# A change to a kernel

A Trainium2 kernel in raw Bass. Each change is traced through the code before it is run; then its result is given, and at the end why.

## The inputs

The reference program's inputs, by name, type and shape:

~~~text
L0_attn_inp: float32 [1, 1024, 256]
L0_attn_rms_w: float32 [256]
L0_attn_w_qkv: float32 [256, 6144]
L0_attn_k_pos: float32 [32, 64, 64]
L0_attn_v_pos: float32 [32, 64, 64]
L0_attn_kc_w: float32 [32, 64, 64, 64]
L0_attn_kc_b: float32 [32, 64]
L0_attn_vc_w: float32 [32, 64, 64, 64]
L0_attn_vc_b: float32 [32, 64]
L0_attn_mem_kv: float32 [2, 32, 4, 64]
L0_attn_w_comb: float32 [256, 96]
L0_attn_b_comb: float32 [96]
L0_attn_w_out: float32 [2048, 256]
L0_ffn_w1: float32 [1024, 256]
L0_ffn_b1: float32 [1024]
L0_ffn_w2: float32 [256, 1024]
L0_ffn_b2: float32 [256]
~~~

## The kernel

This version passes the check below. Parts that the changes do not touch are left out, as marked.

~~~python
from contextlib import ExitStack
import concourse.bass as bass
from concourse import mybir
F32 = mybir.dt.float32
F32R = mybir.dt.float32r
ALU = mybir.AluOpType
ACT = mybir.ActivationFunctionType
AX = mybir.AxisListType
P = 128
S, DIM, H, DH = 1024, 256, 32, 64
W = 128
KW = W + 64
CBS = 64
NB = S // CBS
T = S // P
KT = DIM // P
NP = H // 2
DFF = 1024
FT = DFF // P
SCALE = DH ** -0.5
NEG = -1e30
LN_EPS, RMS_EPS, Q_EPS = 1e-5, 1.1920929e-07, 1e-8
WARM = 18
ROUND = 1.5 * 2 ** 23
PRO_ITEMS = ([f"xr{j}" for j in range(4)] + ["k0", "k1", "v0", "v1", "q0", "q1", "g0", "g1"]
             + [f"xn{j}" for j in range(4)] + ["t0", "t1"])
FFN_ITEMS = [f"h{g}_{f}" for g in range(2) for f in range(FT)]
FFN_OUT = [f"f{g}_{j}" for g in range(2) for j in range(2)]
ORDER = PRO_ITEMS + [x for g in range(2) for x in FFN_ITEMS[g * FT:(g + 1) * FT] + FFN_OUT[g * 2:g * 2 + 2]]
RING0 = len(ORDER)
PAIR_ITEMS = ["k0", "k1", "v0", "v1", "q0", "q1", "t0", "t1", "c0", "c1", "y0", "y1", "y2", "y3"]
LAST_ITEMS = ["c0", "c1", "y0", "y1", "y2", "y3"]
RING_PER_PAIR = len(PAIR_ITEMS)
assert RING0 % 2 == 0 and all(int(x[-1]) % 2 == n % 2 for n, x in enumerate(ORDER))
def layer(nc, inp, rms_w, proj_d, pos_d, conv_d, bias_d, w_comb, b_comb, w_out, w1_d, b1, w2_d, b2, out):
    with ExitStack() as ctx:
        def sb(name, shape, dtype=F32, at=ctx):
            return at.enter_context(nc.sbuf_tensor(name, shape, dtype))
        def sem(name):
            return ctx.enter_context(nc.semaphore(name))
# ... lines 41 to 73 left out
        turned_o = sb("turned_o", [P, 2, 2, 4 * P])
# ... lines 75 to 119 left out
        bank = [ctx.enter_context(nc.psum_tensor(f"bank{n}", [P, 512], F32)) for n in range(8)]
        ring, p_conv, p_sim, p_pt, p_o = bank[0:2], bank[2], bank[3:5], [bank[5], bank[7]], bank[6]
# ... lines 122 to 131 left out
        consts = sem("consts")
# ... lines 133 to 140 left out
        emptied = [sem(f"ring_emptied{n}") for n in range(2)]
# ... lines 142 to 150 left out
        r_ready, p_ready, pt_done, pt_evac = sem("r_ready"), sem("p_ready"), sem("pt_done"), sem("pt_evac")
        pv_done, o_evac = sem("pv_done"), sem("o_evac")
        comp_done = sem("comp_done")
        step_begun, split_begun = sem("step_begun"), sem("split_begun")
        stored = sem("stored")
        FREE_EXP, FREE_PT, FREE_PV, FREE_BANK = 4, 4, 2, 1
        def wait_filled(eng, k):
            eng.wait_ge(filled[k % 2], k // 2 + 1)
        def pro(name):
            return ORDER.index(name)
        class Pair:
            def __init__(self, i, s):
                self.i, self.s, self.p = i, s, i * 2 + s
                self.nxt = None if s == -1 else (1 - s)
                self.nxt_use = i + s
            def ordinal(self, name, items=PAIR_ITEMS):
                return self.p * (RING_PER_PAIR // 2) + (RING0 // 2 + items.index(name) // 2 + 1)
        def ring_wait_free(pe, b, ordinal):
            pe.wait_ge(emptied[b], ordinal - 1)
        block = ctx.enter_context(nc.Block())
        @block.sync
        def _(sp):
            def load_proj(q, s):
                sp.dma_start(proj_w[s][:], proj_d[bass.ds(q, 1)].rearrange("a c k j n -> (a c) k j n")).then_inc(proj_in[s], 16)
            def load_conv(q, s):
                src = conv_d[bass.ds(q, 1)].rearrange("a c t n -> (a c) t n")
                for m in range(4):
                    sp.dma_start(conv_w[s][:, 16 * m:16 * m + 16], src[:, 16 * m:16 * m + 16]).then_inc(conv_in[s], 16)
            def load_bias(q, s):
                sp.dma_start(conv_b[s][0:64], bias_d[bass.ds(q, 1)].rearrange("a r n -> (a r) n")).then_inc(bias_in[s], 16)
            def load_outw(q, s):
                sp.dma_start(out_w[s][:], w_out[bass.ds(q * P, P)]).then_inc(outw_in[s], 16)
            for g in range(4):
                sp.dma_start(acc[:, 2 * g:2 * g + 2], inp[0, 256 * g:256 * g + 256].rearrange("(b p) c -> p b c", p=P)).then_inc(x_in[g], 16)
            sp.dma_start(rms_c[:], rms_w.rearrange("(k p) -> p k", p=P), allow_slow_non_contiguous=True).then_inc(rms_in, 16)
            load_proj(0, 0)
            sp.dma_start(pos_T[:], pos_d).then_inc(pos_in, 16)
            sp.dma_start(w1_s, w1_d).then_inc(w12_in, 16)
            sp.dma_start(w2_s, w2_d).then_inc(w12_in, 16)
            sp.dma_start(b1_c[:], b1.rearrange("(f p) -> p f", p=P), allow_slow_non_contiguous=True).then_inc(small_in, 16)
            sp.dma_start(b2_r[:], b2.partition_broadcast(P)).then_inc(small_in, 16)
            sp.dma_start(bc_r[:], b_comb.partition_broadcast(P)).then_inc(small_in, 16)
            sp.dma_start(wcomb[:], w_comb.rearrange("(k p) n -> p k n", p=P)).then_inc(small_in, 16)
            load_conv(0, 0)
            sp.wait_ge(consts, 1)
            load_bias(0, 0)
            load_outw(0, 0)
            load_proj(1, 1)
            load_bias(1, 1)
            load_outw(1, 1)
            sp.wait_ge(filled[1], pro("f1_1") // 2 + 1)
            load_conv(1, 1)
            def pair(i, s):
                p = i * 2 + s
                sp.wait_ge(filled[1], p * (RING_PER_PAIR // 2) + (RING0 // 2 - 4))
                load_proj(p + 2, s)
                sp.wait_ge(conv_evac, p + 1)
                load_conv(p + 2, s)
                load_bias(p + 2, s)
                sp.wait_ge(filled[1], p * (RING_PER_PAIR // 2) + (RING0 // 2 + RING_PER_PAIR // 2))
                load_outw(p + 2, s)
# ... lines 212 to 214 left out
            for m in range(4):
                sp.wait_ge(emptied[m % 2], (NP - 1) * (RING_PER_PAIR // 2) + (RING0 // 2 + LAST_ITEMS.index(f"y{m}") // 2 + 1))
                sp.dma_start(out[0, 256 * m:256 * m + 256].rearrange("(b p) c -> p b c", p=P),
                             acc[:, 2 * m:2 * m + 2]).then_inc(stored, 16)
            sp.wait_ge(stored, 64)
        @block.gpsimd
        def _(pool):
            n = [0]
            def link(ins):
                n[0] += 1
                ins.then_inc(pch, 1)
                pool.wait_ge(pch, n[0])
# ... lines 227 to 235 left out
            def split_weights(slot, use, q):
                split_high(slot, use, 0)
                split_high(slot, use, 1)
                split_low(slot, q, 0)
                split_low(slot, q, 1)
            def split_high(slot, use, kt):
                if kt == 0:
                    pool.wait_ge(proj_in[slot], (use + 1) * 16)
                    pool.sem_inc(split_begun, 1)
                pool.tensor_copy(out=pw_h[:, kt], in_=proj_w[slot][:, kt]).then_inc(w_split, 1)
            def split_low(slot, q, kt):
                pool.wait_ge(w_split, q * 4 + (kt + 2))
                pool.tensor_tensor(out=pw_l[:, kt], in0=proj_w[slot][:, kt], in1=pw_h[:, kt], op=ALU.subtract).then_inc(w_split, 1)
                if kt == KT - 1:
                    pool.wait_ge(w_split, q * 4 + 4)
# ... lines 251 to 274 left out
            link(pool.tensor_copy(out=cv_bd[:], in_=cv_f[:]))
            pool.tensor_copy(out=pc_T[:].rearrange("p (b n) -> p b n", b=T), in_=cv_f[:].unsqueeze(1).broadcast_to([P, T, P])).then_inc(consts, 1)
            pool.wait_ge(xr_T_ready, 4)
            for b in range(2):
                pool.wait_ge(emptied[b], pro(f"xr{2 + b}") // 2 + 1)
            for kt in range(KT):
                pool.tensor_tensor(out=xr_l[:, kt, 512:1024], in0=xr_T[:, kt, 512:1024], in1=xr_h[:, kt, 512:1024],
# ... lines 282 to 287 left out
            def build(q, slot, kv):
                for h in range(2):
                    r = slice(64 * h, 64 * h + 64)
                    src = (k_T[slot] if kv == 0 else v_T)[r, 0:512].rearrange("p (n t) -> p t n", t=CBS)
                    pos = pos_T[r, bass.ds(q, 1), kv].rearrange("p a t -> p (a t)").unsqueeze(2).broadcast_to([64, CBS, NB // 2])
                    c = 32 * kv + 16 * h
                    pool.tensor_tensor(out=kvb[r, :, c:c + NB // 2], in0=src, in1=pos, op=ALU.add).then_inc(bd_ready, 1)
                    pool.wait_ge(bd_ready, q * 4 + (2 * kv + h + 1))
            pool.wait_ge(emptied[0], pro("v0") // 2 + 1)
            pool.wait_ge(pos_in, 16)
            build(0, 0, 0)
# ... lines 299 to 304 left out
            pool.wait_ge(b2_added, 4)
            pool.wait_ge(filled[1], pro("q1") // 2 + 1)
            split_weights(1, 0, 1)
            for b in range(2):
                pool.wait_ge(filled[b], pro(f"h1_{FT - 2 + b}") // 2 + 1)
            link(pool.memset(prob_pad[:, 0:64], 0.0))
            link(pool.memset(prob[:, :, :, KW:], 0.0))
            def pair(i, s, prep, split):
                pr = Pair(i, s)
                def scale(b):
                    lo = 0 if b else 64
                    pool.wait_ge(r_ready, pr.p * T + (b + 1))
                    pool.tensor_tensor(out=prob[:, b % 4, :, lo:KW], in0=prob[:, b % 4, :, lo:KW],
                                       in1=rloc[:, b].unsqueeze(2).broadcast_to([P, 2, KW - lo]), op=ALU.mult).then_inc(p_ready, 1)
                scale(0)
                scale(1)
                scale(2)
                scale(3)
                if split:
                    pool.wait_ge(filled[1], pr.ordinal("q1"))
                    pool.wait_ge(pc_ready, pr.p + 1)
                    split_high(s, i + 1, 0)
                    split_high(s, i + 1, 1)
                scale(4)
                scale(5)
                if split:
                    split_low(s, pr.p + 2, 0)
                    split_low(s, pr.p + 2, 1)
                scale(6)
                scale(7)
# ... lines 335 to 340 left out
        def _(pe):
            def item_pro(name, fn):
                k = pro(name)
                if k >= 2:
                    pe.wait_ge(emptied[k % 2], k // 2)
                fn(ring[k % 2]).then_inc(filled[k % 2], 1)
            def tr4(blocks):
                def f(ps):
                    for j, a in enumerate(blocks):
                        w = a.shape[0]
                        last = pe.transpose(ps[:, j * w:(j + 1) * w], a, ident[0:w, 0:w])
                    return last
                return f
            def project(j, half):
                def f(ps):
                    parts = [(w, x, kt) for kt in range(KT) for w, x in ((pw_h, xr_h), (pw_l, xr_h), (pw_h, xr_l))]
                    for n, (w, x, kt) in enumerate(parts):
                        last = pe.matmul(ps[:], w[:, kt, j, :], x[:, kt, half * 512:half * 512 + 512],
                                         start=(n == 0), stop=(n == len(parts) - 1))
                    return last
                return f
            def v_back():
                for j in range(T):
                    for h in range(2):
                        d = slice(64 * h, 64 * h + 64)
                        last = pe.transpose(ring[h][:, 64 * j:64 * j + 64], v_T[d, j * P:(j + 1) * P], ident[d, d])
                        if j == T - 1:
                            last.then_inc(filled[h], 1)
            def conv(slot, t0, t1):
                for t in range(t0, t1):
                    for kv in range(2):
                        g = 64 * (t % 2) + 32 * kv
                        last = pe.matmul(p_conv[g:g + 32, 0:64], kvb[:, t, 32 * kv:32 * kv + 32],
                                         conv_w[slot][:, t, 64 * kv:64 * kv + 64],
                                         start=(t < 2), stop=(t >= CBS - 2), skip_group_check=True,
                                         tile_position=(0, g))
                return last
            pe.wait_ge(consts, 2)
            for _ in range(WARM):
                pe.matmul(p_pt[1][:, 0:P], ident[:], ident[:], start=True, stop=True)
# ... lines 381 to 391 left out
            pe.wait_ge(wsum, 2)
            pe.matmul(p_pt[1][:, 0:2], ones[:], wstat[:, 0:2], start=True, stop=True).then_inc(wtot, 1)
            for half in range(2):
                item_pro(f"q{half}", project(0, half))
            pe.wait_ge(small_in, 64)
            for g in range(2):
                def f(ps, g=g):
                    for j in range(4):
                        for kt in range(KT):
                            last = pe.matmul(ps[:, j * 96:(j + 1) * 96], xr_T[:, kt, (4 * g + j) * P:(4 * g + j + 1) * P],
                                             wcomb[:, kt], start=(kt == 0), stop=(kt == KT - 1))
                    return last
# ... lines 404 to 413 left out
            for b in range(2):
                pe.wait_ge(emptied[b], pro(f"t{b}") // 2)
            v_back()
            conv(0, 48, CBS).then_inc(conv_done, 1)
            pe.wait_ge(wt_ready, 1)
            for g in range(2):
                for ft in range(FT):
                    def f(ps, g=g, ft=ft):
                        for kt in range(KT):
                            for x in (xn_h, xn_l):
                                last = pe.matmul(ps[:], w1_T[:, kt, ft * P:(ft + 1) * P], x[:, kt, g * 512:g * 512 + 512],
                                                 start=(kt == 0 and x is xn_h), stop=(kt == KT - 1 and x is xn_l))
                        return last
                    item_pro(f"h{g}_{ft}", f)
                for j in range(2):
                    def f(ps, g=g, j=j):
                        for m in range(2):
                            for ft in range(FT):
                                if g == j == m == ft == 0:
                                    pe.wait_ge(wt_ready, 2)
                                if j == m == 0:
                                    pe.wait_ge(g_split, FT * g + ft + 1)
                                for x in (g_h, g_l):
                                    last = pe.matmul(ps[:, m * DIM:(m + 1) * DIM], x[:, ft, (2 * j + m) * P:(2 * j + m + 1) * P],
                                                     w2_T[:, ft], start=(ft == 0 and x is g_h), stop=(ft == FT - 1 and x is g_l))
                        return last
                    item_pro(f"f{g}_{j}", f)
            def sims(p, s, step):
                if p + step:
                    pe.wait_ge(sim_read, p * T + 2 * step)
                for b in (2 * step, 2 * step + 1):
                    for sub in range(2):
                        q = b * P + 64 * sub
                        for h in range(2):
                            r = slice(64 * h, 64 * h + 64)
                            keys = k_T[s][r, q - W:q + 64] if b else k_T[s][r, 0:P]
                            if b + sub == 0:
                                keys = k_T[s][r, 0:64].unsqueeze(1).broadcast_to([64, 2, 64])
                            to = p_sim[h][64 * sub:64 * sub + 64, (b % 2) * 256 + (0 if b else 64):(b % 2) * 256 + KW]
                            if b + sub == 0:
                                to = to.rearrange("p (a n) -> p a n", a=2)
                            last = pe.matmul(to, q_T[s][r, q:q + 64], keys, start=True, stop=True, skip_group_check=True)
                    last.then_inc(sim_done, 1)
            def pair(i, s, prep):
                pr = Pair(i, s)
                p, nx = pr.p, pr.nxt
                def item(name, fn):
                    b = int(name[1]) % 2
                    ring_wait_free(pe, b, pr.ordinal(name, PAIR_ITEMS if prep else LAST_ITEMS))
                    fn(ring[b]).then_inc(filled[b], 1)
                def turn_probs(step):
                    pe.wait_ge(pt_evac, p * T + (2 * step + FREE_BANK))
                    for b in (2 * step, 2 * step + 1):
                        pe.wait_ge(p_ready, p * T + (b + 1))
                        for h in range(2):
                            for c in range(0 if b else 1, 2):
                                for sub in range(2):
                                    q = slice(64 * sub, 64 * sub + 64)
                                    n = 256 * c + 128 * (b % 2) + 64 * h
                                    f = ((b % 4) * 2 + h) * 256 + 64 * (1 - sub) + W * c
                                    last = pe.transpose(p_pt[sub][:, n:n + 64], prob_pad[q, f:f + P], ident[q, q])
                        last.then_inc(pt_done, 1)
                def pv(step):
                    if step == 0:
                        pe.wait_ge(o_evac, p * 2 + FREE_BANK)
                    pe.wait_ge(pt_evac, p * T + (2 * step + 2 + FREE_BANK))
                    for b in (2 * step, 2 * step + 1):
                        for c in range(0 if b else 1, 2):
                            for h in range(2):
                                last = pe.matmul(p_o[64 * h:64 * h + 64, (b % 4) * P:(b % 4 + 1) * P].rearrange("p (s n) -> p s n", s=2),
                                                 v_tok[s][:, b - 1 + c, 64 * h:64 * h + 64], prob_T[:, :, c, b % 2, h],
                                                 start=(b == 0), stop=True, skip_group_check=True)
                        last.then_inc(pv_done, 1)
                def comp_turn():
                    pe.wait_ge(pc_ready, p + 1)
                    for b in range(2):
                        ring_wait_free(pe, b, pr.ordinal(f"c{b}", PAIR_ITEMS if prep else LAST_ITEMS))
                    for j in range(T):
                        for sub in range(2):
                            q = slice(64 * sub, 64 * sub + 64)
                            last = pe.transpose(ring[sub][0:96, 64 * j:64 * j + 64],
                                                c_p[q, j].rearrange("p a n -> p (a n)").bitcast(F32), ident[q, q])
                            if j == T - 1:
                                last.then_inc(filled[sub], 1)
                def comp_out(half):
                    if half == 0:
                        for b in range(2):
                            pe.wait_ge(emptied[b], pr.ordinal(f"c{b}", PAIR_ITEMS if prep else LAST_ITEMS))
                    else:
                        pe.wait_ge(o_evac, p * 2 + (1 + FREE_BANK))
                    pe.matmul(p_o[:].rearrange("p (b s n) -> p b s n", b=4, s=2), cv_bd[:],
                              pc_T[:].rearrange("p (s b n) -> p b s n", s=2, b=T)[:, 4 * half:4 * half + 4],
                              start=(half == 1), stop=(half == 0), skip_group_check=True).then_inc(comp_done, 1)
                def y(j):
                    half = j // 2
                    def f(ps):
                        for m in range(2):
                            c = (2 * (j % 2) + m) * P
                            last = pe.matmul(ps[:, m * DIM:(m + 1) * DIM], o_T[:, half, c:c + P], out_w[s][:], start=True, stop=True)
                        return last
                    pe.wait_ge(o_evac, p * 2 + (half + 1 + FREE_BANK))
                    pe.wait_ge(outw_in[s], (i + 1) * 16)
                    item(f"y{j}", f)
                pe.wait_ge(conv_evac, p + 1)
                for h in range(2):
                    pe.matmul(ck_ps[64 * h:64 * h + 64, 16 * h:16 * h + 16], conv_s[:], sel[:, 16 * h:16 * h + 16],
                              start=True, stop=True, skip_group_check=True)
                pe.matmul(cv_ps, sel_v[:].rearrange("p a b -> p (a b)"), conv_s[:], start=True, stop=True,
                          skip_group_check=True).then_inc(sel_done, 1)
                if prep:
                    pe.wait_ge(w_split, p * 4 + 8)
                    item("k0", project(1, 0))
                    item("k1", project(1, 1))
                pe.wait_ge(ckcv, p + 1)
                for g in range(4):
                    last = pe.matmul(cst_ps[32 * g:32 * g + 32], ck_bd[:], q_T[s][:, g * 256:(g + 1) * 256],
                                     start=True, stop=True, skip_group_check=True)
                last.then_inc(csT_done, 1)
                sims(p, s, 1)
                pe.wait_ge(csT_evac, p + 1)
                for j in range(2):
                    last = pe.transpose(p_conv[:, 256 + j * P:256 + (j + 1) * P], cs_T[:, j * P:(j + 1) * P], ident[:])
                last.then_inc(csim_done, 1)
                if prep:
                    item("v0", project(2, 0))
                    item("v1", project(2, 1))
                turn_probs(0)
                if prep:
                    item("q0", project(0, 0))
                    item("q1", project(0, 1))
                sims(p, s, 2)
                if prep:
                    pe.wait_ge(bd2_ready, p * 8 + 12)
                    pe.wait_ge(conv_in[nx], (pr.nxt_use + 1) * 64)
                    pe.wait_ge(csim_read, p + 1)
                    conv(nx, 0, 16)
                    for half in range(2):
                        pe.wait_ge(emptied[half], pr.ordinal(f"v{half}"))
                        ring_wait_free(pe, half, pr.ordinal(f"t{half}"))
                    v_back()
                turn_probs(1)
                pv(0)
                sims(p, s, 3)
                comp_turn()
                if prep:
                    conv(nx, 16, 32)
                pv(1)
                comp_out(0)
                turn_probs(2)
                if prep:
                    conv(nx, 32, 48)
                comp_out(1)
                pv(2)
                y(0)
                y(1)
                turn_probs(3)
                if prep:
                    conv(nx, 48, CBS).then_inc(conv_done, 1)
                pv(3)
                if prep:
                    sims(p + 1, nx, 0)
                y(2)
                y(3)
            pe.wait_ge(consts, 4)
            for b in range(2):
                pe.wait_ge(emptied[b], pro(f"q{b}") // 2 + 1)
            sims(0, 0, 0)
            for i in range(NP // 2 - 1):
                pair(i, 0, True)
                pair(i, 1, True)
            pair(NP // 2 - 1, 0, True)
            pair(NP // 2 - 1, 1, False)
        @block.scalar
        def _(act):
            def item_pro(name):
                k = pro(name)
                assert k % 2 == 0
                act.wait_ge(filled[0], k // 2 + 1)
                return ring[0]
            def take(name, slot, ps):
                if name == "k0":
                    return act.copy(k_T[slot][:, 0:512], ps[:])
                if name == "v0":
                    return act.copy(v_T[:, 0:512], ps[:])
                if name == "q0":
                    return act.mul(q_T[slot][:, 0:512], ps[:], SCALE)
                if name == "t0":
                    return act.copy(v_tok[slot][:, :, 0:64], ps[:].rearrange("p (b n) -> p b n", b=T))
                return act.copy(pc_T[0:96, 0:512], ps[0:96, :])
            def load_table(func):
                act.activation(unused[:, 0:1], unused[:, 1:2], func)
            act.wait_ge(consts, 1)
            load_table(ACT.Sqrt)
            for r in range(2):
# ... lines 608 to 610 left out
            for kt in range(KT):
                ps = item_pro(f"xr{2 * kt}")
                act.activation(xr_T[:, kt, 0:512], ps[:], ACT.Copy, scale=rms_c[:, kt:kt + 1]).then_inc(xr_T_ready, 1)
                act.activation(xr_h[:, kt, 0:512], ps[:], ACT.Copy, scale=rms_c[:, kt:kt + 1]).then_inc(emptied[0], 1)
            def abs_sums(n, w_s):
                act.wait_ge(w12_in, 32)
                for half in range(2):
                    part = w_s[:, half:half + 1] if n == 0 else w_s[:, 4 * half:4 * half + 4]
                    if n + half:
                        act.wait_ge(wabs, 2 * n + half)
                    act.activation(w_abs.rearrange("p (a b) -> p a b", a=part.shape[1]), part, ACT.Abs,
                                   accum_out=wstat[:, 4 + 2 * n + half:5 + 2 * n + half]).then_inc(wabs, 1)
            act.wait_ge(consts, 3)
            abs_sums(0, w1_s)
            take("k0", 0, item_pro("k0")).then_inc(emptied[0], 1)
            abs_sums(1, w2_s)
            take("v0", 0, item_pro("v0")).then_inc(emptied[0], 1)
            take("q0", 0, item_pro("q0")).then_inc(emptied[0], 1)
            ps = item_pro("g0")
            act.copy(sig[:, 0:4].rearrange("p b n -> p (b n)"), ps[:, 0:384]).then_inc(emptied[0], 1)
            load_table(ACT.Gelu)
            for kt in range(KT):
                for half in range(2):
                    wait_filled(act, pro(f"xn{2 * kt + half}"))
                    act.copy(xn_h[:, kt, 512 * half:512 * half + 512], ring[half][:]).then_inc(xn_h_ready, 1)
            take("t0", 0, item_pro("t0")).then_inc(emptied[0], 1)
            for n_w, (w_T, w_s) in enumerate(((w1_T, w1_s), (w2_T, w2_s))):
                act.wait_ge(wq_ready, n_w + 1)
                if n_w == 0:
                    act.wait_ge(filled[1], pro("xn3") // 2 + 1)
                else:
                    act.wait_ge(filled[1], pro("g1") // 2 + 1)
                act.activation(w_T[:], w_s, ACT.Copy, bias=-ROUND).then_inc(wt_ready, 1)
            act.wait_ge(small_in, 64)
            act.wait_ge(bd_ready, 4)
            for g in range(2):
                for ft in range(FT):
                    k = pro(f"h{g}_{ft}")
                    n = FT * g + ft
                    wait_filled(act, k)
                    if n >= 4:
                        act.wait_ge(g_split, n - 3)
                    act.activation(g_f[ft % 4], ring[k % 2][:], ACT.Gelu, bias=b1_c[:, ft:ft + 1]).then_inc(emptied[k % 2], 1)
                    if ft % 2 == 0:
                        act.wait_ge(emptied[0], k // 2 + 1)
                        act.copy(g_h[:, ft], g_f[ft % 4]).then_inc(gh_ready, 1)
                if g == 0:
# ... lines 658 to 662 left out
                    load_table(ACT.Gelu)
            def exps(p, b):
                lo = 0 if b else 64
                act.wait_ge(sim_read, p * T + (b + 1))
                act.wait_ge(pt_done, p * T + (b + 1))
                for h in range(2):
                    act.activation(prob[:, b % 4, h, lo:KW], s_neg[:, b % 2, h, lo:KW], ACT.Exp, bias=ncol[:, b, h:h + 1],
                                   scale=-1.0, accum_out=lsum[:, b, h:h + 1]).then_inc(exp_done, 1)
            def pair(i, s, prep):
                pr = Pair(i, s)
                p = pr.p
                def evac(name):
                    act.wait_ge(filled[0], pr.ordinal(name, PAIR_ITEMS if prep else LAST_ITEMS))
                    take(name, s if name == "c0" else pr.nxt, ring[0]).then_inc(emptied[0], 1)
                def turned(step):
                    act.wait_ge(pt_done, p * T + (2 * step + 2 + FREE_PT))
                    act.wait_ge(pv_done, p * T + (2 * step + FREE_PV))
                    lo = 0 if step else 128
                    for sub in range(2):
                        act.copy(turned_o[:, 0, sub, lo:], p_pt[sub][:, lo:]).then_inc(pt_evac, 1)
                def built(n):
                    act.wait_ge(bd2_ready, p * 8 + (2 * n + 4))
                def second_half(name):
                    act.wait_ge(filled[1], pr.ordinal(name))
                    if name == "k1":
                        built(2)
                        last = act.copy(k_T[pr.nxt][:, 512:1024], ring[1][:])
                    elif name == "v1":
                        built(4)
                        last = act.copy(v_T[:, 512:1024], ring[1][:])
                    else:
                        last = act.mul(q_T[pr.nxt][:, 512:1024], ring[1][:], SCALE)
                    last.then_inc(emptied[1], 1)
                if prep:
                    built(1)
                    evac("k0")
                act.wait_ge(csT_done, p + 1)
                act.copy(cs_T[:], cst_ps).then_inc(csT_evac, 1)
                if prep:
                    second_half("k1")
                exps(p, 2)
                exps(p, 3)
                if prep:
                    built(3)
                    evac("v0")
                    second_half("v1")
                turned(0)
                if prep:
                    evac("q0")
                act.wait_ge(cs_ready, p + 1)
                act.activation(c_e[:], c_s[:], ACT.Exp).then_inc(ce_ready, 1)
                if prep:
                    second_half("q1")
                    evac("t0")
                exps(p, 4)
                exps(p, 5)
                turned(1)
                evac("c0")
                exps(p, 6)
                exps(p, 7)
                turned(2)
                turned(3)
                if prep:
                    exps(p + 1, 0)
                    exps(p + 1, 1)
            act.wait_ge(consts, 4)
            exps(0, 0)
            exps(0, 1)
            for i in range(NP // 2 - 1):
                load_table(ACT.Exp)
                pair(i, 0, True)
                pair(i, 1, True)
            pair(NP // 2 - 1, 0, True)
            pair(NP // 2 - 1, 1, False)
        @block.vector
        def _(dve):
            n = [0]
            def link(ins):
                n[0] += 1
                ins.then_inc(dch, 1)
                dve.wait_ge(dch, n[0])
            def item_pro(name):
                k = pro(name)
                dve.wait_ge(filled[k % 2], k // 2 + 1)
                return ring[k % 2]
# ... lines 748 to 767 left out
            def take(name, slot, ps):
                if name == "k1":
                    return dve.tensor_copy(k_T[slot][:, 512:1024], ps[:])
                if name == "v1":
                    return dve.tensor_copy(v_T[:, 512:1024], ps[:])
                if name == "q1":
                    return dve.tensor_scalar(q_T[slot][:, 512:1024], ps[:], SCALE, None, ALU.mult)
                if name == "t1":
                    return dve.tensor_copy(v_tok[slot][:, :, 64:128], ps[:].rearrange("p (b n) -> p b n", b=T))
                return dve.tensor_copy(pc_T[0:96, 512:1024], ps[0:96, :])
            def build(q, kv, half, ps):
                for h in range(2):
                    r = slice(64 * h, 64 * h + 64)
                    pos = pos_T[r, q, kv].unsqueeze(2).broadcast_to([64, CBS, NB // 2])
                    c = 32 * kv + 16 * h + NB // 2 * half
                    dve.tensor_tensor(out=kvb[r, :, c:c + NB // 2], in0=ps[r, :].rearrange("p (n t) -> p t n", t=CBS),
                                      in1=pos, op=ALU.add).then_inc(bd2_ready, 1)
            dve.wait_ge(rms_in, 16)
            for kt in range(KT):
                ps = item_pro(f"xr{2 * kt + 1}")
                dve.tensor_scalar(xr_T[:, kt, 512:1024], ps[:], rms_c[:, kt:kt + 1], None, ALU.mult).then_inc(xr_T_ready, 1)
                dve.tensor_scalar(xr_h[:, kt, 512:1024], ps[:], rms_c[:, kt:kt + 1], None, ALU.mult).then_inc(emptied[1], 1)
            dve.wait_ge(xr_T_ready, 4)
            for b in range(2):
                dve.wait_ge(emptied[b], pro(f"xr{2 + b}") // 2 + 1)
            for kt in range(KT):
                dve.tensor_tensor(out=xr_l[:, kt, 0:512], in0=xr_T[:, kt, 0:512], in1=xr_h[:, kt, 0:512],
                                  op=ALU.subtract).then_inc(x_split[0], 1)
            for b in range(T):
                dve.tensor_scalar(xc[:, b], acc[:, b], mv[:, b, 0:1], stat[:, 6, b:b + 1], ALU.subtract, ALU.mult).then_inc(xn_ready, 1)
            dve.wait_ge(consts, 3)
            dve.wait_ge(pos_in, 16)
            def prep0(name):
                ps = item_pro(name)
                if name in ("k1", "v1"):
                    build(0, int(name == "v1"), 1, ps)
                take(name, 0, ps).then_inc(emptied[1], 1)
            prep0("k1")
            dve.wait_ge(wabs, 4)
# ... lines 807 to 815 left out
            ps = item_pro("g1")
            dve.tensor_copy(sig[:, 4:8].rearrange("p b n -> p (b n)"), ps[:, 0:384]).then_inc(emptied[1], 1)
            def ternary(n_w, w_s):
                dve.wait_ge(wscale, 1)
                link(dve.tensor_scalar(w_s, w_s, wstat[:, 8 + n_w:9 + n_w], 1.0, ALU.mult, ALU.min))
                dve.tensor_scalar(w_s, w_s, -1.0, ROUND, ALU.max, ALU.add).then_inc(wq_ready, 1)
            ternary(0, w1_s)
            for kt in range(KT):
                for half in range(2):
                    ps = item_pro(f"xn{2 * kt + half}")
                    c = slice(512 * half, 512 * half + 512)
                    dve.wait_ge(xn_h_ready, 2 * kt + half + 1)
                    dve.tensor_tensor(out=xn_l[:, kt, c], in0=ps[:], in1=xn_h[:, kt, c], op=ALU.subtract).then_inc(emptied[half], 1)
            prep0("t1")
            ternary(1, w2_s)
            for b in range(2):
                dve.wait_ge(emptied[b], pro(f"g{b}") // 2 + 1)
            dve.tensor_tensor(out=sig[:], in0=sig[:], in1=bc_r[:].unsqueeze(1).broadcast_to([P, T, 3 * H]), op=ALU.add).then_inc(glog, 1)
            def conv_out(q, slot, use):
                dve.wait_ge(conv_done, q + 1)
                dve.wait_ge(bias_in[slot], (use + 1) * 16)
                dve.tensor_tensor(out=conv_s[:], in0=p_conv[:, 0:64], in1=conv_b[slot][:], op=ALU.add).then_inc(conv_evac, 1)
            conv_out(0, 0, 0)
            dve.wait_ge(b2_added, 4)
            for g in range(2):
                for ft in range(FT):
                    n_h = FT * g + ft
                    dve.wait_ge(emptied[ft % 2], pro(f"h{g}_{ft}") // 2 + 1)
                    if ft % 2:
                        link(dve.tensor_copy(g_h[:, ft], g_f[ft % 4]))
                    else:
                        dve.wait_ge(gh_ready, n_h // 2 + 1)
                    dve.tensor_tensor(out=g_l[:, ft], in0=g_f[ft % 4], in1=g_h[:, ft], op=ALU.subtract).then_inc(g_split, 1)
                if g == 0:
                    dve.wait_ge(gexp, 2)
                    link(dve.reciprocal(sig[:, 0:4], sig[:, 0:4]))
                for j in range(2):
                    ps = item_pro(f"f{g}_{j}")
                    a = acc[:, 4 * g + 2 * j:4 * g + 2 * j + 2].rearrange("p b c -> p (b c)")
                    dve.tensor_tensor(out=a, in0=a, in1=ps[:], op=ALU.add).then_inc(emptied[pro(f"f{g}_{j}") % 2], 1)
                if g == 0:
                    link(dve.reciprocal(sig[:, 4:8], sig[:, 4:8]))
                    sg = sig[:].rearrange("p b (q h k) -> p q b h k", h=2, k=3)
                    dve.tensor_tensor(out=gate[:, :, 0], in0=sg[:, :, :, :, 0], in1=sg[:, :, :, :, 1], op=ALU.add).then_inc(gates, 1)
                    dve.tensor_copy(gate[:, :, 1], sg[:, :, :, :, 2]).then_inc(gates, 1)
            dve.wait_ge(gates, 2)
            CCHAIN, LCHAIN = 8, 5
            def scores(p, b):
                lo = 0 if b else 64
                dve.wait_ge(sim_done, p * T + (b // 2 * 2 + 2))
                dve.wait_ge(exp_done, (p * T + b) * 2 + 2)
                dve.sem_inc(step_begun, 1)
                for h in range(2):
                    ins = dve.tensor_tensor_reduce(
                        out=s_neg[:, b % 2, h, lo:KW], in0=p_sim[h][:, (b % 2) * 256 + lo:(b % 2) * 256 + KW],
                        in1=mask_l[:, 1 if b else 0, lo:], scale=-1.0, scalar=-NEG * 2, op0=ALU.add, op1=ALU.min,
                        accum_out=ncol[:, b, h:h + 1])
                ins.then_inc(sim_read, 1)
            def pair(i, s, prep):
                pr = Pair(i, s)
                p = pr.p
                c, l = [0], [0]
                def link_c(ins):
                    c[0] += 1
                    ins.then_inc(cchain, 1)
                    dve.wait_ge(cchain, p * CCHAIN + c[0])
                def build_from(name):
                    b = int(name[1])
                    dve.wait_ge(filled[b], pr.ordinal(name))
                    build(p + 1, int(name[0] == "v"), b, ring[b])
                def evac(name):
                    dve.wait_ge(filled[1], pr.ordinal(name, PAIR_ITEMS if prep else LAST_ITEMS))
                    take(name, s if name == "c1" else pr.nxt, ring[1]).then_inc(emptied[1], 1)
                def row_scale(b, n=1):
                    l[0] += 1
                    dve.wait_ge(exp_done, (p * T + b + n - 1) * 2 + (2 + FREE_EXP))
                    dve.reciprocal(rinv[:, b:b + n], lsum[:, b:b + n]).then_inc(lchain, 1)
                    dve.wait_ge(lchain, p * LCHAIN + l[0])
                    dve.tensor_tensor(out=rloc[:, b:b + n], in0=rinv[:, b:b + n], in1=gate[:, p, 0, b:b + n],
                                      op=ALU.mult).then_inc(r_ready, n)
                def y_add(j):
                    dve.wait_ge(filled[j % 2], pr.ordinal(f"y{j}", PAIR_ITEMS if prep else LAST_ITEMS))
                    a = acc[:, 2 * j:2 * j + 2].rearrange("p b c -> p (b c)")
                    dve.tensor_tensor(out=a, in0=a, in1=ring[j % 2][:], op=ALU.add).then_inc(emptied[j % 2], 1)
                def o_out(half):
                    dve.wait_ge(comp_done, p * 2 + half + 1)
                    dve.wait_ge(pv_done, p * T + (4 * half + 4 + FREE_PV))
                    dve.tensor_copy(o_T[:, half], p_o[:]).then_inc(o_evac, 1)
                dve.wait_ge(sel_done, p + 1)
                for h in range(2):
                    dve.tensor_copy(ck_bd[64 * h:64 * h + 64, 16 * h:16 * h + 16], ck_ps[64 * h:64 * h + 64, 16 * h:16 * h + 16])
                link_c(dve.tensor_tensor(out=cv_f[0:96].rearrange("p (h o) -> p h o", h=2), in0=cv_ps.unsqueeze(1).broadcast_to([96, 2, DH]),
                                         in1=block_m[0:96], op=ALU.mult))
                link_c(dve.tensor_copy(cv_bd[0:96], cv_f[0:96]))
                dve.tensor_tensor(out=cv_bd[64:96], in0=cv_f[64:96], in1=cv_bd[64:96], op=ALU.subtract).then_inc(ckcv, 1)
                row_scale(0, 2)
                if prep:
                    build_from("k0")
                    build_from("k1")
                scores(p, 2)
                scores(p, 3)
                dve.wait_ge(csim_done, p + 1)
                dve.tensor_tensor(out=c_s[:], in0=csim_ps, in1=mask_c[:].unsqueeze(2).broadcast_to([P, T, 2, NB]), op=ALU.add).then_inc(csim_read, 1)
                if prep:
                    build_from("v0")
                    build_from("v1")
                dve.wait_ge(csim_read, p + 1)
                cs2 = c_s[:].rearrange("p b h n -> p (b h) n")
                link_c(dve.tensor_reduce(c_m[:], cs2, AX.X, ALU.max))
                dve.tensor_tensor(out=cs2, in0=cs2, in1=c_m[:].unsqueeze(2).broadcast_to([P, 2 * T, NB]), op=ALU.subtract).then_inc(cs_ready, 1)
                row_scale(2, 2)
                dve.wait_ge(ce_ready, p + 1)
                ce2 = c_e[:].rearrange("p b h n -> p (b h) n")
                link_c(dve.tensor_reduce(c_l[:], ce2, AX.X, ALU.add))
                link_c(dve.reciprocal(c_r[:], c_l[:]))
                link_c(dve.tensor_tensor(out=c_g[:], in0=c_r[:], in1=gate[:, p, 1].rearrange("p b h -> p (b h)"), op=ALU.mult))
                link_c(dve.tensor_tensor(out=c_f[:].rearrange("p b (h n) -> p (b h) n", h=2), in0=ce2,
                                         in1=c_g[:].unsqueeze(2).broadcast_to([P, 2 * T, NB]), op=ALU.mult))
                link_c(dve.tensor_copy(c_p[:, :, 0:3:2], c_f[:].unsqueeze(2).broadcast_to([P, T, 2, 2 * NB])))
                dve.tensor_tensor(out=c_p[:, :, 1], in0=c_f[:], in1=c_p[:, :, 0], op=ALU.subtract).then_inc(pc_ready, 1)
                scores(p, 4)
                if prep:
                    evac("t1")
                scores(p, 5)
                row_scale(4)
                row_scale(5)
                evac("c1")
                scores(p, 6)
                scores(p, 7)
                o_out(0)
                row_scale(6, 2)
                y_add(0)
                y_add(1)
                if prep:
                    conv_out(p + 1, pr.nxt, pr.nxt_use)
                o_out(1)
                if prep:
                    scores(p + 1, 0)
                    scores(p + 1, 1)
                y_add(2)
                y_add(3)
                assert c[0] == CCHAIN and l[0] == LCHAIN, (c, l)
            dve.wait_ge(consts, 4)
            scores(0, 0)
            scores(0, 1)
            for i in range(NP // 2 - 1):
                pair(i, 0, True)
                pair(i, 1, True)
            pair(NP // 2 - 1, 0, True)
            pair(NP // 2 - 1, 1, False)
_INS = ["L0_attn_inp", "L0_attn_rms_w", "proj", "pos", "conv", "bias", "L0_attn_w_comb", "L0_attn_b_comb",
        "L0_attn_w_out", "w1", "L0_ffn_b1", "w2", "L0_ffn_b2"]
def laid_out(inputs):
    import numpy as _np
    a = {name: _np.asarray(value) for name, value in inputs.items()}
    a["proj"] = a["L0_attn_w_qkv"].reshape(KT, P, 3, NP, P).transpose(3, 1, 0, 2, 4)
    pos = _np.stack([a["L0_attn_k_pos"], a["L0_attn_v_pos"]])
    a["pos"] = pos.reshape(2, NP, 2, CBS, DH).transpose(2, 4, 1, 0, 3).reshape(P, NP, 2, CBS)
    conv = _np.stack([a["L0_attn_kc_w"], a["L0_attn_vc_w"]])
    a["conv"] = conv.transpose(1, 3, 4, 0, 2).reshape(NP, P, CBS, 2 * DH)
    bias = _np.zeros((NP, 2, 2, NB, DH), a["L0_attn_kc_b"].dtype)
    for kv, name in enumerate(("L0_attn_kc_b", "L0_attn_vc_b")):
# ... lines 978 to 982 left out
def kernel(**inputs):
# ... lines 984 to 986 left out
    from concourse.bass_utils import run_bass_kernel_spmd as _run
    nc = _bacc.Bacc("TRN2", target_bir_lowering=False, num_devices=1)
    arrays, args = {}, []
    data = laid_out(inputs)
    for name in _INS:
        a = _np.ascontiguousarray(data[name])
        arrays[f"in_{name}_dram"] = a
        args.append(nc.dram_tensor(f"in_{name}_dram", a.shape, _mybir.dt.from_np(a.dtype), kind="ExternalInput").ap())
    args.append(nc.dram_tensor("out_0_dram", (1, S, DIM), F32, kind="ExternalOutput").ap())
# ... lines 996 to 999 left out
~~~

## The check

Each version is built for the chip and then run in the instruction-level simulator with its race detector on. The run must end, and the outputs must be finite and agree with the reference within bounds. A version can fail by a data race, a semaphore race, a deadlock, NaN or inf, wrong values, a read of memory that it has not written, or a refusal by the build. The simulator fills memory that was never written with NaN and refuses most reads of bytes that still belong to an earlier tile.

## Change 1, to the kernel above

~~~diff
--- before.py
+++ after.py
@@ -474,15 +474,15 @@
                                     last = pe.transpose(p_pt[sub][:, n:n + 64], prob_pad[q, f:f + P], ident[q, q])
                         last.then_inc(pt_done, 1)
                 def pv(step):
-                    if step == 0:
-                        pe.wait_ge(o_evac, p * 2 + FREE_BANK)
+                    if step % 2 == 0:
+                        pe.wait_ge(o_evac, p * 2 + (step // 2 + FREE_BANK))
                     pe.wait_ge(pt_evac, p * T + (2 * step + 2 + FREE_BANK))
                     for b in (2 * step, 2 * step + 1):
                         for c in range(0 if b else 1, 2):
                             for h in range(2):
                                 last = pe.matmul(p_o[64 * h:64 * h + 64, (b % 4) * P:(b % 4 + 1) * P].rearrange("p (s n) -> p s n", s=2),
                                                  v_tok[s][:, b - 1 + c, 64 * h:64 * h + 64], prob_T[:, :, c, b % 2, h],
-                                                 start=(b == 0), stop=True, skip_group_check=True)
+                                                 start=(b == 0 or (b == 4 and c == 0)), stop=True, skip_group_check=True)
                         last.then_inc(pv_done, 1)
                 def comp_turn():
                     pe.wait_ge(pc_ready, p + 1)
@@ -496,14 +496,11 @@
                             if j == T - 1:
                                 last.then_inc(filled[sub], 1)
                 def comp_out(half):
-                    if half == 0:
-                        for b in range(2):
-                            pe.wait_ge(emptied[b], pr.ordinal(f"c{b}", PAIR_ITEMS if prep else LAST_ITEMS))
-                    else:
-                        pe.wait_ge(o_evac, p * 2 + (1 + FREE_BANK))
+                    for b in range(2):
+                        pe.wait_ge(emptied[b], pr.ordinal(f"c{b}", PAIR_ITEMS if prep else LAST_ITEMS))
                     pe.matmul(p_o[:].rearrange("p (b s n) -> p b s n", b=4, s=2), cv_bd[:],
                               pc_T[:].rearrange("p (s b n) -> p b s n", s=2, b=T)[:, 4 * half:4 * half + 4],
-                              start=(half == 1), stop=(half == 0), skip_group_check=True).then_inc(comp_done, 1)
+                              start=False, stop=True, skip_group_check=True).then_inc(comp_done, 1)
                 def y(j):
                     half = j // 2
                     def f(ps):
@@ -538,11 +535,10 @@
                     item("v0", project(2, 0))
                     item("v1", project(2, 1))
                 turn_probs(0)
+                sims(p, s, 2)
                 if prep:
                     item("q0", project(0, 0))
                     item("q1", project(0, 1))
-                sims(p, s, 2)
-                if prep:
                     pe.wait_ge(bd2_ready, p * 8 + 12)
                     pe.wait_ge(conv_in[nx], (pr.nxt_use + 1) * 64)
                     pe.wait_ge(csim_read, p + 1)
@@ -562,22 +558,18 @@
                 turn_probs(2)
                 if prep:
                     conv(nx, 32, 48)
+                pv(2)
                 comp_out(1)
-                pv(2)
                 y(0)
                 y(1)
                 turn_probs(3)
                 if prep:
+                    sims(p + 1, nx, 0)
+                pv(3)
+                if prep:
                     conv(nx, 48, CBS).then_inc(conv_done, 1)
-                pv(3)
-                if prep:
-                    sims(p + 1, nx, 0)
                 y(2)
                 y(3)
-            pe.wait_ge(consts, 4)
-            for b in range(2):
-                pe.wait_ge(emptied[b], pro(f"q{b}") // 2 + 1)
-            sims(0, 0, 0)
             for i in range(NP // 2 - 1):
                 pair(i, 0, True)
                 pair(i, 1, True)
@@ -678,7 +670,7 @@
                     act.wait_ge(pt_done, p * T + (2 * step + 2 + FREE_PT))
                     act.wait_ge(pv_done, p * T + (2 * step + FREE_PV))
                     lo = 0 if step else 128
-                    for sub in range(2):
+                    for sub in range(1 if step > 1 else 2):
                         act.copy(turned_o[:, 0, sub, lo:], p_pt[sub][:, lo:]).then_inc(pt_evac, 1)
                 def built(n):
                     act.wait_ge(bd2_ready, p * 8 + (2 * n + 4))
@@ -705,17 +697,19 @@
                 if prep:
                     built(3)
                     evac("v0")
+                turned(0)
+                if prep:
                     second_half("v1")
-                turned(0)
-                if prep:
-                    evac("q0")
                 act.wait_ge(cs_ready, p + 1)
                 act.activation(c_e[:], c_s[:], ACT.Exp).then_inc(ce_ready, 1)
                 if prep:
+                    evac("q0")
+                exps(p, 4)
+                if prep:
                     second_half("q1")
+                exps(p, 5)
+                if prep:
                     evac("t0")
-                exps(p, 4)
-                exps(p, 5)
                 turned(1)
                 evac("c0")
                 exps(p, 6)
@@ -859,7 +853,7 @@
                     dve.tensor_tensor(out=gate[:, :, 0], in0=sg[:, :, :, :, 0], in1=sg[:, :, :, :, 1], op=ALU.add).then_inc(gates, 1)
                     dve.tensor_copy(gate[:, :, 1], sg[:, :, :, :, 2]).then_inc(gates, 1)
             dve.wait_ge(gates, 2)
-            CCHAIN, LCHAIN = 8, 5
+            CCHAIN, LCHAIN = 8, 4
             def scores(p, b):
                 lo = 0 if b else 64
                 dve.wait_ge(sim_done, p * T + (b // 2 * 2 + 2))
@@ -901,6 +895,10 @@
                     dve.wait_ge(comp_done, p * 2 + half + 1)
                     dve.wait_ge(pv_done, p * T + (4 * half + 4 + FREE_PV))
                     dve.tensor_copy(o_T[:, half], p_o[:]).then_inc(o_evac, 1)
+                def turned(step):
+                    dve.wait_ge(pt_done, p * T + (2 * step + 2 + FREE_PT))
+                    dve.wait_ge(pv_done, p * T + (2 * step + FREE_PV))
+                    dve.tensor_copy(turned_o[:, 0, 1], p_pt[1][:]).then_inc(pt_evac, 1)
                 dve.wait_ge(sel_done, p + 1)
                 for h in range(2):
                     dve.tensor_copy(ck_bd[64 * h:64 * h + 64, 16 * h:16 * h + 16], ck_ps[64 * h:64 * h + 64, 16 * h:16 * h + 16])
@@ -924,6 +922,8 @@
                 link_c(dve.tensor_reduce(c_m[:], cs2, AX.X, ALU.max))
                 dve.tensor_tensor(out=cs2, in0=cs2, in1=c_m[:].unsqueeze(2).broadcast_to([P, 2 * T, NB]), op=ALU.subtract).then_inc(cs_ready, 1)
                 row_scale(2, 2)
+                scores(p, 4)
+                scores(p, 5)
                 dve.wait_ge(ce_ready, p + 1)
                 ce2 = c_e[:].rearrange("p b h n -> p (b h) n")
                 link_c(dve.tensor_reduce(c_l[:], ce2, AX.X, ALU.add))
@@ -933,25 +933,24 @@
                                          in1=c_g[:].unsqueeze(2).broadcast_to([P, 2 * T, NB]), op=ALU.mult))
                 link_c(dve.tensor_copy(c_p[:, :, 0:3:2], c_f[:].unsqueeze(2).broadcast_to([P, T, 2, 2 * NB])))
                 dve.tensor_tensor(out=c_p[:, :, 1], in0=c_f[:], in1=c_p[:, :, 0], op=ALU.subtract).then_inc(pc_ready, 1)
-                scores(p, 4)
                 if prep:
                     evac("t1")
-                scores(p, 5)
-                row_scale(4)
-                row_scale(5)
+                row_scale(4, 2)
+                scores(p, 6)
                 evac("c1")
-                scores(p, 6)
                 scores(p, 7)
                 o_out(0)
+                turned(2)
                 row_scale(6, 2)
                 y_add(0)
                 y_add(1)
-                if prep:
+                turned(3)
+                if prep:
+                    scores(p + 1, 0)
+                o_out(1)
+                if prep:
+                    scores(p + 1, 1)
                     conv_out(p + 1, pr.nxt, pr.nxt_use)
-                o_out(1)
-                if prep:
-                    scores(p + 1, 0)
-                    scores(p + 1, 1)
                 y_add(2)
                 y_add(3)
                 assert c[0] == CCHAIN and l[0] == LCHAIN, (c, l)
~~~

### Trace

1. The hunks in order.
 - PE `pv`: the `o_evac` wait now covers steps 0 and 2, and `start` also holds at b=4, c=0 (bank 6, `p_o`).
 - PE `comp_out`: both halves wait on `emptied` for c0 and c1, and both use `start=False`.
 - PE `pair`: `sims(p, s, 2)` moves ahead of q0/q1.
 - PE `pair` tail: `pv(2)` goes before `comp_out(1)`, and `sims(p + 1, nx, 0)` and `pv(3)` go before the last conv.
 - PE prologue: `pe.wait_ge(consts, 4)`, two `emptied` waits for q0/q1 and `sims(0, 0, 0)` are removed.
 - ACT `turned`: only sub 0 for steps 2 and 3. ACT `pair`: v1, q0, q1, t0 move among the exps.
 - DVE: `LCHAIN` becomes 4. A new `turned` copies bank 7 to `turned_o[:, 0, 1]`.
 - DVE `pair`: scores 4 and 5 go before the `ce_ready` wait, `row_scale(4, 2)` replaces two calls, and `o_out(1)`, `turned` and `conv_out` are reordered.

2. `pv` start flag: does `start` at b=4 destroy anything? At b=4, c=0 the h=0 matmul writes partitions 0-63 and h=1 writes 64-127. Each starts its own quadrants. The Trainium skill's PSUM page states that `first_mm` clears the bits of the whole 2 KiB bank on the written quadrants. Then b=4, c=1 adds, b=5, 6, 7 meet clear bits and overwrite on c=0, and c=1 adds. `comp_out(1)` follows `pv(2)`: columns 0-255 add, while columns 256-511 have clear bits and are overwritten. Then `pv(3)` adds there. Half 0 has the same shape, with b=0 running c=1 only. The sums hold.

3. Is `p_o` overwritten before it is copied out? `pv(2)` waits for `o_evac >= p*2 + 2`. With one free count that is `o_out(0)` of this pair. For step 0 the value is p*2+1, the previous pair's `o_out(1)`. Both halves are guarded, and `comp_out(1)` follows `pv(2)` on the PE. The waits agree with the reads.

4. `pt_evac` now has increments from two engines. At p=0, `turned(2)` gives ACT +1 and DVE +1, taking 1+4 to 1+6. `turn_probs(3)` waits for 7 and so needs both. `turned(3)` needs `pt_done` for blocks 6 and 7, which only follow that wait, so its increments cannot fill in early. `pv(3)` waits for 9. The new DVE read of `p_pt[1]` is in PSUM with an SBUF output, a legal pair for VectorE. The bank goes back to the PE only after the count, and `turned_o` is guarded by `pv_done`. No mixing is found.

5. Chains: `row_scale(0, 2)`, `(2, 2)`, `(4, 2)`, `(6, 2)` make l=4, equal to `LCHAIN`. `link_c` calls: cv_f, cv_bd, c_m, c_l, c_r, c_g, c_f, c_p make 8. The assertion holds. `row_scale(4, 2)` waits for `(p*T + 5)*2 + 6`, met by exps 5.

6. DVE scores 4 and 5 come earlier. Scores 4 waits for `sim_done` p*T+6 from `sims(p, s, 2)`, which the PE issues after `turn_probs(0)` and which needs `sim_read` p*T+4, given by scores 3. Scores 5 waits for `exp_done` of block 3, which ACT runs before `cs_ready`. In steady state no cycle appears here. ACT's exps 4 and 5 get `sim_read` from these scores before the DVE waits on `ce_ready`.

7. PE tail: `sims(p + 1, nx, 0)` waits for `sim_read` p*T+8, that is scores(p,7), which precedes DVE `o_out(0)`. The PE then reaches `pv(3)`, which needs `turned(3)` from both engines. DVE `turned(3)` follows y0/y1, both issued earlier by the PE. This closes for a middle pair such as p=5, where the value is 48. For the last pair `prep` is false and the sims are skipped.

8. Removed prologue: who now fills the similarity banks for blocks 0 and 1 of pair 0? `sims` is called inside `pair` as `sims(p, s, 1)`, `(p, s, 2)`, `(p, s, 3)` and `sims(p + 1, nx, 0)`. The last covers step 0 of pairs 1 to 15. For p=0, step 0 the only call was the removed `sims(0, 0, 0)`. Every PE line from `def sims` to the loop is printed, so no hidden call stands there.

9. The consumers of that call remain. DVE after `consts` 4 runs `scores(0, 0)`, whose first wait is `dve.wait_ge(sim_done, p * T + (b // 2 * 2 + 2))`, here 2. `sim_done` is incremented only by `last.then_inc(sim_done, 1)` in `sims`. Its value is 0, so the DVE stops before its own `pair(0, 0)`.

10. Can the PE still bring it to 2? In `pair(0, 0, True)` the PE passes `conv_evac >= 1`, since `conv_out(0, 0, 0)` is earlier on the DVE. It issues the sel matmuls, k0 and k1, then meets `pe.wait_ge(ckcv, p + 1)`, value 1. `ckcv` is incremented in the DVE's `pair`, which is not reached. Even past it, `sims(0, 0, 1)` would wait for `sim_read >= 2`, given by `scores(0, 0)` and `scores(0, 1)`. ACT's `exps(0, 0)` waits for `sim_read >= 1` too. Pool's `scale(0)` waits on `r_ready` from the DVE. All of them hang on the DVE.

11. Does dropping `consts` 4 open a race before the stop? The sel matmuls precede `ckcv`. The h items needed ACT, which waits for `bd_ready` 4. Pool increments that in `build`, after its copies of `cv_bd` and `pc_T`, so the PE is ordered behind Pool's printed constants through `emptied`. Which engine writes `sel` is in lines left out. The q_T read by the cst matmuls lies behind `ckcv` and is never reached. k0 and k1 keep their `emptied` and `w_split` waits.

12. Weighing: the bank-6 flags, the split `pt_evac` count and the reordered scores all close. The removed first similarity call does not: `sim_done` stays at 0 with the DVE waiting for 2 and the PE waiting for `ckcv` 1. This holds on every schedule and occurs at the first pair, before any output is stored. The forecast is a hang.

Verdict before the run: it deadlocks (chance of passing: 2 in 100).

### Result

The version deadlocked.

~~~text
DeadlockException: Deadlock detected!
simulate(): machine quiescent with 44 timeline(s) still parked — deadlock:
  core 0 I-1290: parked on SemWait { wait: SyncWait { sync_type: semaphore, id: 144, ant_name: Some("ckcv"), wait_mode: sem_ge_imm, wait_value: Some(1), wait_reg: None }, receive_overhead_ns: 29 }
  core 0 I-354: parked on SemWait { wait: SyncWait { sync_type: semaphore, id: 162, ant_name: Some("r_ready"), wait_mode: sem_ge_imm, wait_value: Some(1), wait_reg: None }, receive_overhead_ns: 35 }
[cut]
~~~

## Trying a fix

Steps 8 to 10 found it. The first parked line, `ckcv` with `wait_value` 1, is the PE in pair 0; the second, `r_ready` 1, is Pool's `scale(0)`. Both need the DVE, held at `sim_done` 2. The repair restores `sims(0, 0, 0)` and the waits guarding its operands.

~~~diff
--- before.py
+++ after.py
@@ -571,4 +571,8 @@
                 y(2)
                 y(3)
+            pe.wait_ge(consts, 4)
+            for b in range(2):
+                pe.wait_ge(emptied[b], pro(f"q{b}") // 2 + 1)
+            sims(0, 0, 0)
             for i in range(NP // 2 - 1):
                 pair(i, 0, True)
~~~

The first similarity call brings `sim_done` to 2, so `scores(0, 0)` and `scores(0, 1)` run and the DVE reaches `ckcv`. Each later pair still gets step 0 once, from the preceding tail. The risk is a fault that the early stop hid: the two-engine `pt_evac` count, the bank 6 start flags or the reordered DVE work. Their printed waits all close, so a pass is likely. Chance of passing: 90 in 100.

The patched version passed the check.

The patch cures the fault: the run ended with outputs within bounds, though the patched version was not run on a chip. It takes back only the prologue removal and keeps every other hunk. No run tested a hunk alone. Of "the waits guarding its operands", the two on `emptied` order the call behind the q copies; what `consts` 4 guards rests partly on left-out lines. No other place needed mending to pass the check.

## Why change 1 failed

A wait for at least a count passes only if the increments that reach it have already arrived or stand where their queue can still reach them. Here the first wait in `scores` needs `sim_done` 2 for pair 0, and `sims` is the only printed place that raises it. Before the change, the prologue call supplied that count ahead of the PE's first `pair`. A chip would hang too, since the wait has no other producer in the printed code that can run before the DVE has passed the wait (not run).

The trace in hindsight. The forecast of a hang was right. Step 8 decided it, by listing every remaining call of `sims`; steps 9 and 10 followed the missing count to the parked engines. Step 2 is wrong in one detail: in program order `comp_out(1)` stands between `pv(2)` and `pv(3)`, so blocks 6 and 7 meet set bits and add on c=0 as well, as the step's own later sentence says; only block 5 meets clear bits. Half 0 also differs in shape, since `comp_out(0)` follows `pv(1)` and adds over all 512 columns. The sums still hold, so its conclusion stands. Step 11 set aside who writes `sel`, which rests on left-out lines. The patched version, which keeps every other hunk, passed with them together: the bank-6 start flags, `pt_evac` raised by two engines, the chain counts 4 and 8, and the reordered scores and sims. That bears out the conclusions of steps 2 to 7 for the simulator.

To carry over. When a reordering of a software pipeline removes a prologue call, list the remaining calls by pair and step, and check that the first wait of each consumer, here `sim_done` >= 2 in `scores(0, 0)`, still has a producer that can run before that consumer has passed the wait.
